# Closing the layer-1 neighbour sums: the partial sum is seeded into PSUM by an identity matmul, and ScalarE evacuates the finished chunks in place of VectorE

A Trainium2 kernel in raw Bass, reviewed for correctness before it was run.

## The reference

~~~python
import numpy as np
import jax
import jax.numpy as jnp
def _softmax(x, axis=-1):
    return jax.nn.softmax(x, axis=axis)
def _gelu(x):
    return jax.nn.gelu(x, approximate=True)
def _silu(x):
    return jax.nn.silu(x)
def _sigmoid(x):
    return jax.nn.sigmoid(x)
def _layernorm(x, axis=-1, eps=1e-05):
    m = jnp.mean(x, axis=axis, keepdims=True)
    v = jnp.var(x, axis=axis, keepdims=True)
    return (x - m) / jnp.sqrt(v + eps)
def _scatter_add(tgt, idx, src, axis=0):
    return tgt.at[idx].add(src)
def _segment_sum(src, seg, n):
    return jax.ops.segment_sum(src, seg, n)
kernel_name = 'mk_gnn_resnorm_d4_gnn_r16_69f51c'
def setup_inputs(seed: int=0):
    np.random.seed(seed)
    _w = jnp.asarray
    def _rec_inputs():
        import jax
        import jax.numpy as jnp
        _gk = jax.random.key(seed)
        x = -0.0003713 + 1 * jax.random.normal(jax.random.fold_in(_gk, 1), (6250, 128), jnp.float32)
        _s = jax.random.randint(jax.random.fold_in(_gk, 2), (100000,), 0, 6250, jnp.int32)
        _d = jax.random.randint(jax.random.fold_in(_gk, 3), (100000,), 0, 6250, jnp.int32)
        _loop = jnp.arange(6250, dtype=jnp.int32)
        src = jnp.concatenate([_s, _d, _loop])
        dst = jnp.concatenate([_d, _s, _loop])
        _o = jnp.argsort(dst, stable=True)
        src = src[_o]
        dst = dst[_o]
        edge_attr_16 = 0.000254156 + 0.999948 * jax.random.normal(jax.random.fold_in(_gk, 11), (206250, 16), jnp.float32)
        return (x, src, dst, edge_attr_16)
    x, src, dst, edge_attr_16 = _rec_inputs()
    def _L0_gnn_setup():
        import jax, jax.numpy as jnp
        import numpy as np
        N_NODES = 6250
        N_EDGES = 50000
        D_IN = 128
        D_OUT = 128
        E_DIM = 16
        key = jax.random.key(seed)
        k1, k2, k3, k4, k5 = jax.random.split(key, 5)
        x = jax.random.normal(k1, (N_NODES, D_IN), dtype=jnp.float32)
        edge_index = jax.random.randint(k2, (2, N_EDGES), 0, N_NODES, dtype=jnp.int64)
        edge_attr = jax.random.normal(k3, (N_EDGES, E_DIM), dtype=jnp.float32)
        W = jax.random.uniform(k4, (D_IN, D_OUT), dtype=jnp.float32, minval=-1.0, maxval=1.0) * float(np.sqrt(6.0 / (D_IN + D_OUT)))
        edge_w = jax.random.uniform(k5, (E_DIM, D_OUT), dtype=jnp.float32, minval=-1.0, maxval=1.0) * float(np.sqrt(6.0 / (E_DIM + D_OUT)))
        b = jnp.zeros((D_OUT,), dtype=jnp.float32)
        return {'x': x, 'edge_index': edge_index, 'edge_attr': edge_attr, 'W': W, 'edge_w': edge_w, 'b': b}
    _L0_gnn_all = _L0_gnn_setup()
    _L0_gnn_in = {k: v for k, v in _L0_gnn_all.items() if k in ('W', 'edge_w', 'b')}
    del _L0_gnn_all
    def _L1_gnn_setup():
        import jax, jax.numpy as jnp
        import numpy as np
        N_NODES = 3125
        N_EDGES = 37500
        D = 128
        H = 128
        key = jax.random.key(seed)
        k1, k2, k3, k4 = jax.random.split(key, 4)
        x = jax.random.normal(k1, (N_NODES, D), dtype=jnp.float32)
        edge_index = jax.random.randint(k2, (2, N_EDGES), 0, N_NODES, dtype=jnp.int64)
        scale = 1.0 / np.sqrt(D)
        W_l = jax.random.normal(k3, (H, D), dtype=jnp.float32) * scale
        b_l = jnp.zeros((H,), dtype=jnp.float32)
        W_r = jax.random.normal(k4, (H, D), dtype=jnp.float32) * scale
        return {'x': x, 'edge_index': edge_index, 'W_l': W_l, 'b_l': b_l, 'W_r': W_r}
    _L1_gnn_all = _L1_gnn_setup()
    _L1_gnn_in = {k: v for k, v in _L1_gnn_all.items() if k in ('W_l', 'b_l', 'W_r')}
    del _L1_gnn_all
    def _L2_gnn_setup():
        import jax, jax.numpy as jnp
        import numpy as np
        EPS = 1e-06
        key = jax.random.key(seed)
        k1, k2, k3 = jax.random.split(key, 3)
        N, E, CIN, COUT = (3125, 50000, 128, 128)
        x = jax.random.normal(k1, (N, CIN), dtype=jnp.float32)
        edge_index = jax.random.randint(k2, (2, E), 0, N, dtype=jnp.int64)
        limit = float(np.sqrt(6.0 / (CIN + COUT)))
        weight = jax.random.uniform(k3, (CIN, COUT), minval=-limit, maxval=limit, dtype=jnp.float32)
        bias = jnp.zeros((COUT,), dtype=jnp.float32)
        return {'x': x, 'edge_index': edge_index, 'weight': weight, 'bias': bias}
    _L2_gnn_all = _L2_gnn_setup()
    _L2_gnn_in = {k: v for k, v in _L2_gnn_all.items() if k in ('weight', 'bias')}
    del _L2_gnn_all
    def _L3_gnn_setup():
        import jax, jax.numpy as jnp
        import numpy as np
        N_NODES = 6250
        N_EDGES = 100000
        D_IN = 128
        D_HID = 128
        BN_EPS = 1e-05
        key = jax.random.key(seed)
        ks = jax.random.split(key, 8)
        x = jax.random.normal(ks[0], (N_NODES, D_IN), dtype=jnp.float32)
        edge_index = jax.random.randint(ks[1], (2, N_EDGES), 0, N_NODES, dtype=jnp.int64)
        sw = 1.0 / np.sqrt(D_IN)
        gcn_w = jax.random.normal(ks[2], (D_IN, D_HID), dtype=jnp.float32) * sw
        lin_w = jax.random.normal(ks[3], (D_IN, D_HID), dtype=jnp.float32) * sw
        gate_w = jax.random.normal(ks[4], (D_HID, D_HID), dtype=jnp.float32) * sw
        return {'x': x, 'edge_index': edge_index, 'gcn_w': gcn_w, 'gcn_b': jnp.zeros((D_HID,), jnp.float32), 'lin_w': lin_w, 'lin_b': jnp.zeros((D_HID,), jnp.float32), 'gate_w': gate_w, 'gate_b': jnp.zeros((D_HID,), jnp.float32), 'bn_gamma': jnp.ones((D_HID,), jnp.float32), 'bn_beta': jnp.zeros((D_HID,), jnp.float32)}
    _L3_gnn_all = _L3_gnn_setup()
    _L3_gnn_in = {k: v for k, v in _L3_gnn_all.items() if k in ('gcn_w', 'gcn_b', 'lin_w', 'lin_b', 'gate_w', 'gate_b', 'bn_gamma', 'bn_beta')}
    del _L3_gnn_all
    return {'x': x, 'src': src, 'dst': dst, 'edge_attr_16': edge_attr_16, 'L0_gnn_W': _L0_gnn_in['W'], 'L0_gnn_edge_w': _L0_gnn_in['edge_w'], 'L0_gnn_b': _L0_gnn_in['b'], 'L1_gnn_W_l': _L1_gnn_in['W_l'], 'L1_gnn_b_l': _L1_gnn_in['b_l'], 'L1_gnn_W_r': _L1_gnn_in['W_r'], 'L2_gnn_weight': _L2_gnn_in['weight'], 'L2_gnn_bias': _L2_gnn_in['bias'], 'L3_gnn_gcn_w': _L3_gnn_in['gcn_w'], 'L3_gnn_gcn_b': _L3_gnn_in['gcn_b'], 'L3_gnn_lin_w': _L3_gnn_in['lin_w'], 'L3_gnn_lin_b': _L3_gnn_in['lin_b'], 'L3_gnn_gate_w': _L3_gnn_in['gate_w'], 'L3_gnn_gate_b': _L3_gnn_in['gate_b'], 'L3_gnn_bn_gamma': _L3_gnn_in['bn_gamma'], 'L3_gnn_bn_beta': _L3_gnn_in['bn_beta']}
def reference(x, src, dst, edge_attr_16, L0_gnn_W, L0_gnn_edge_w, L0_gnn_b, L1_gnn_W_l, L1_gnn_b_l, L1_gnn_W_r, L2_gnn_weight, L2_gnn_bias, L3_gnn_gcn_w, L3_gnn_gcn_b, L3_gnn_lin_w, L3_gnn_lin_b, L3_gnn_gate_w, L3_gnn_gate_b, L3_gnn_bn_gamma, L3_gnn_bn_beta):
    import jax
    import jax.numpy as jnp
    def _L0_gnn_ref(x, edge_index, edge_attr, W, edge_w, b):
        import jax, jax.numpy as jnp
        import numpy as np
        N_NODES = 6250
        N_EDGES = 50000
        D_IN = 128
        D_OUT = 128
        E_DIM = 16
        src, dst = (edge_index[0], edge_index[1])
        xw = x @ W
        ew = edge_attr @ edge_w
        msg = xw[src] * ew
        out = jax.ops.segment_sum(msg, dst, num_segments=x.shape[0])
        out = out + b
        return out
    def _L1_gnn_ref(x, edge_index, W_l, b_l, W_r):
        import jax, jax.numpy as jnp
        import numpy as np
        N_NODES = 3125
        N_EDGES = 37500
        D = 128
        H = 128
        src = edge_index[0]
        dst = edge_index[1]
        n = x.shape[0]
        msgs = x[src]
        agg_sum = jax.ops.segment_sum(msgs, dst, num_segments=n)
        deg = jax.ops.segment_sum(jnp.ones((src.shape[0],), dtype=x.dtype), dst, num_segments=n)
        agg = agg_sum / jnp.maximum(deg, 1.0)[:, None]
        out = agg @ W_l.T + b_l + x @ W_r.T
        return out
    def _L2_gnn_ref(x, edge_index, weight, bias):
        import jax, jax.numpy as jnp
        import numpy as np
        EPS = 1e-06
        N = x.shape[0]
        src, dst = (edge_index[0], edge_index[1])
        ones = jnp.ones(src.shape, dtype=x.dtype)
        src_deg = jax.ops.segment_sum(ones, src, num_segments=N)
        dst_deg = jax.ops.segment_sum(ones, dst, num_segments=N)
        src_inv = jax.lax.rsqrt(src_deg + EPS)
        dst_inv = jax.lax.rsqrt(dst_deg + EPS)
        edge_norm = src_inv[src] * dst_inv[dst]
        msg = x[src] * edge_norm[:, None]
        aggregated = jax.ops.segment_sum(msg, dst, num_segments=N)
        return aggregated @ weight + bias
    def _L3_gnn_ref(x, edge_index, gcn_w, gcn_b, lin_w, lin_b, gate_w, gate_b, bn_gamma, bn_beta):
        import jax, jax.numpy as jnp
        import numpy as np
        N_NODES = 6250
        N_EDGES = 100000
        D_IN = 128
        D_HID = 128
        BN_EPS = 1e-05
        N = x.shape[0]
        loop = jnp.arange(N, dtype=edge_index.dtype)
        src = jnp.concatenate([edge_index[0], loop])
        dst = jnp.concatenate([edge_index[1], loop])
        deg = jax.ops.segment_sum(jnp.ones(src.shape, x.dtype), dst, num_segments=N)
        dinv = jax.lax.rsqrt(jnp.maximum(deg, 1e-12))
        norm = dinv[src] * dinv[dst]
        h = x @ gcn_w
        msg = h[src] * norm[:, None]
        z = jax.ops.segment_sum(msg, dst, num_segments=N) + gcn_b
        z = jnp.tanh(z)
        g = jax.nn.sigmoid(z @ gate_w + gate_b)
        xl = x @ lin_w + lin_b
        out = jax.nn.relu((1.0 - g) * xl + g * z)
        mean = out.mean(axis=0)
        var = out.var(axis=0)
        out = (out - mean) * jax.lax.rsqrt(var + BN_EPS) * bn_gamma + bn_beta
        return out
    edge_index = jnp.stack([src, dst])
    x = _layernorm(x + _L0_gnn_ref(x, edge_index, edge_attr_16, L0_gnn_W, L0_gnn_edge_w, L0_gnn_b), axis=-1)
    x = _layernorm(x + _L1_gnn_ref(x, edge_index, L1_gnn_W_l, L1_gnn_b_l, L1_gnn_W_r), axis=-1)
    x = _layernorm(x + _L2_gnn_ref(x, edge_index, L2_gnn_weight, L2_gnn_bias), axis=-1)
    x = _layernorm(x + _L3_gnn_ref(x, edge_index, L3_gnn_gcn_w, L3_gnn_gcn_b, L3_gnn_lin_w, L3_gnn_lin_b, L3_gnn_gate_w, L3_gnn_gate_b, L3_gnn_bn_gamma, L3_gnn_bn_beta), axis=-1)
    return x
_drawn_inputs = setup_inputs
def setup_inputs(seed=0):
    import zlib
    import numpy as np
    out = dict(_drawn_inputs(seed))
    spreads = {'L0_gnn_b': (0.0, 0.1),
     'L1_gnn_b_l': (0.0, 0.1),
     'L2_gnn_bias': (0.0, 0.1),
     'L3_gnn_gcn_b': (0.0, 0.1),
     'L3_gnn_lin_b': (0.0, 0.1),
     'L3_gnn_gate_b': (0.0, 0.636),
     'L3_gnn_bn_gamma': (1.0, 0.2),
     'L3_gnn_bn_beta': (0.0, 0.1)}
    factors = {}
    for name, (base, spread) in spreads.items():
        noise = np.random.default_rng([zlib.crc32(name.encode()), seed]).standard_normal(out[name].shape)
        drawn = base * np.exp(spread * noise) if base else spread * noise
        out[name] = jnp.asarray(drawn.astype(out[name].dtype))
    for name, factor in factors.items():
        out[name] = (out[name] * factor).astype(out[name].dtype)
    return out
~~~

## The kernel before

This version passed the check below.

Parts that the change does not touch are left out, as marked.

~~~python
from contextlib import ExitStack
import concourse.bass as bass
from concourse import mybir
F32 = mybir.dt.float32
F16 = mybir.dt.float16
I32 = mybir.dt.int32
ALU = mybir.AluOpType
ACT = mybir.ActivationFunctionType
AX = mybir.AxisListType
N = 6250
E = 206250
D = 128
ED = 16
P = 128
NB = -(-N // P)
NP = NB * P
T8 = 8
SN = 32
NH = 2 * max(-(-E // (2 * T8 * P)), NP // (2 * SN) + 1)
NI = NH // 2
T = NH * T8
WIN = 64
NA = NP // SN
NPR = SN // 2
KW = 2 * NB
GP = 4
GA = NPR // GP
AW = GP * KW
SL = 128
BL = P // NPR
NPB = -(-NP // (2 * P))
QE = 512
QN = T * P // QE
FE = 16
FN = QE // FE
NG = 4
LAG = 5
HS = 3
FW = 256
ET = -(-E // P)
FAR = 16384
YW = NP + WIN
BT = 7
NT = NB // BT
CH = 16
CN = CH * SN
NPAIR = NP // (2 * CN)
TAIL = NP - 2 * NPAIR * CN
SCALE = 1024.0
LAST = N - (NB - 1) * P
NCH = 2 * NPAIR + 1
HALF_B = 25
LATE = {"turned_x": 0, "lin": 4, "linear_x": 9, "turned_z": 17, "gate": 26}
LATE_TAIL = {"turned_x": 0, "lin": 9, "linear_x": 18, "turned_z": 36, "gate": 47}
XT_CUTS = [0, 1, 3, 5, NT]
CB = CN // P
TURNS = [(NT + 1 - s) // 2 for s in range(2)]
CHJ = 14
CD = CHJ * SN
NCK = NA // CHJ
GB = 3
NG1 = 15
LB = GB * NG1
NL = NB - LB
JB = 8
RING = 4
REDO_ROWS = 3 + 3 * NT
REDO_WALK = REDO_ROWS + 5 * NT + 2 * NT + 2
NJOB = NH - 2
EARLY = range(LAG + 4, 81, 2)
# ... lines 71 to 80 left out
MADE_AT = adjacency_steps()
MADE = [[j for j in range(NA) if MADE_AT[j] == n] for n in range(NH)]
SLOTS_AT = {MADE_AT[BL * b] - 3: b for b in range(NPB)}
ALL_MADE = MADE_AT[NA - 1]
LAST_SLOTS = MADE_AT[BL * (NPB - 1)] - 3
# ... lines 86 to 114 left out
FOLDS, TURNS_X, LINS, SUMS, DONE = in_loop_jobs()
assert all(LB - 4 <= done <= LB for done in DONE) and NB - LB + 4 <= JB
KEPT = 2
FRESH = KEPT + 1 + RING
JOB_AT = {n: i for i, n in enumerate(sorted(SUMS))}
STEP_OF = {g: n for n, g in FOLDS.items()}
TURN_OF = {g: n for n, g in TURNS_X.items()}
assert all(LINS_AT + 3 <= TURN_OF[g + 1] + 3 for LINS_AT, g in LINS.items() if g + 1 < NG1)
def evacs(n):
    return sum(1 for jobs in (FOLDS, TURNS_X, LINS, SUMS) for at in jobs if at <= n)
def build(nc, xT_d, x_d, ea_d, src_d, dst_d, next_d, edges_d, firstq_d, first16_d, half_d, w_d, vec_d, out_d):
    ctx = ExitStack()
    with ctx:
        def sb(name, shape, dt=F32):
            return ctx.enter_context(nc.sbuf_tensor(name, shape, dt))
        def sem(name):
            return ctx.enter_context(nc.semaphore(name))
        xw_d = nc.dram_tensor("xw", [NP, D], F32, kind="Internal").ap()
        at_d = nc.dram_tensor("at", [NA, P, NB * SN], F16, kind="Internal").ap()
        first_d = nc.dram_tensor("first_edges", [NPB * P, 1], I32, kind="Internal").ap()
        deg_d = nc.dram_tensor("node_degrees", [NPB * 2 * P], F32, kind="Internal").ap()
# ... lines 136 to 144 left out
        BIG = sb("big", [P, 2 * CH * NB * SN], F16)
# ... lines 146 to 247 left out
        rows_d = nc.dram_tensor("rows", [NP, 2 * D], F16, kind="Internal").ap()
# ... lines 249 to 257 left out
        PB = ctx.enter_context(nc.psum_tensor("pb", [P, 8, 512], F32))
# ... lines 259 to 304 left out
        S = sems("dense_", "main evac lin y stats")
# ... lines 306 to 319 left out
        LAST_BANK = (0, 1, 4, 5)
        def needs(q):
            return -(-min((CB * q + CB) * P, NP) // CD)
        parts_v = [parts[:, k] for k in range(2)]
        parts_of = {1: parts_v, 2: [parts_x[:, k] for k in range(2)], 3: parts_v}
        at_v = [a.rearrange("p (c h d) -> p c h d", h=NB, d=SN) for a in at]
        Y_OF = {1: x, 2: y, 3: x}
        WGT = {1: W_L1, 2: W_L2, 3: W_GCN}
        DST_SCALE = {1: scale_l1, 2: dst_l2, 3: dst_l3}
        ON_SCALE = {2: on_l2, 3: on_l3}
# ... lines 330 to 349 left out
        def last_piece_in(eng, c):
# ... lines 351 to 354 left out
            eng.dma_start(room[:, 0:CHJ * size * SN].rearrange("p (h n) -> p h n", h=CHJ),
                          at_d[CHJ * c:CHJ * c + CHJ, :, DONE[c] * SN:NB * SN].rearrange("h p n -> p h n")).then_inc(came, 16)
        def blocks(a, t):
            return a[:, bass.ds(t * BT, BT), :]
        def width(j):
            return min(CB, NB - CB * (j % NCH))
        def rows_of_chunk(a, j):
            q = j % NCH
            return a[:, CB * q:CB * q + width(j)]
        def chunk_load(sp, j, b0, b1, done):
            q, c, nh = j % NCH, j % 2, width(j) * P // SN
            sp.dma_start(at[c].rearrange("p (h n) -> p h n", h=CH)[:, 0:nh, b0 * SN:b1 * SN],
                         at_d[CH * q:CH * q + nh, :, b0 * SN:b1 * SN].rearrange("h p n -> p h n")).then_inc(done, 16)
        def chunk_in(sp, j):
            chunk_load(sp, j, 0, HALF_B, s_at[j % 2][0])
# ... lines 370 to 376 left out
        POOL_ALL = 2 + 6 * 2 * NPAIR
# ... lines 378 to 383 left out
        def general_sync(sp, k, g_off):
            g = s_g[k]
            before = max(k - 1, 0)
            with sp.If(g_off > 0):
# ... lines 388 to 392 left out
                else:
# ... lines 394 to 401 left out
                    for part_of in range(2):
                        sp.dma_start(rows_d[:, part_of * D:part_of * D + D].rearrange("(b p) f -> p b f", p=P), parts_of[k][part_of]).then_inc(g["table"], 16)
                with sp.Fori(0, NH) as n:
                    sp.wait_ge(g["used"], before * NH + n)
# ... lines 406 to 426 left out
        def general_pe(pe, k):
# ... lines 428 to 464 left out
            if k > 0:
                with pe.Fori(0, NB) as b:
                    pe.wait_ge(g["block"], before * NB + b + 1)
                    pe.wait_ge(g["lin"], before * NB + b)
                    nc.tensor.matmul(PB[:, 4, 0:D], g_block, wts[:, WGT[k], :], start=True, stop=True).then_inc(g["mm"], 1)
            pe.wait_ge(g["done"], before + 1)
            if k >= 2:
# ... lines 472 to 536 left out
        def _(sp):
            sp.dma_start(firstq_i, firstq_d.broadcast_to([P, QN])).then_inc(s_in["firsts"], 16)
            sp.dma_start(wts[:, W_L0, :], w_d[W_L0]).then_inc(s_in["w0"], 16)
            for part_of in range(4):
                c0, c1 = XT_CUTS[part_of] * BT * P, XT_CUTS[part_of + 1] * BT * P
                sp.dma_start(xT[:, c0:c1], xT_d[:, c0:c1]).then_inc(s_in[f"xT{part_of}"], 16)
            sp.dma_start(wts[:, 1:7, :], w_d[1:7].rearrange("w k n -> k w n")).then_inc(s_in["w"], 16)
            with nc.allow_non_contiguous_dma(reason="128 numbers, once"):
# ... lines 545 to 592 left out
            for c in range(FRESH, NCK):
                sp.wait_ge(s_piece, c - RING)
                last_piece_in(sp, c)
            sp.wait_ge(s_msg, 2 * NH)
# ... lines 597 to 600 left out
            sp.wait_ge(s_part, NG1)
            sp.wait_ge(s_jev, evacs(NH))
            sp.wait_ge(s_piece, KEPT)
            chunk_in(sp, 0)
            sp.wait_ge(s_add, NH)
            sp.wait_ge(s_piece, NCK)
            g_off = off(sp)
            with sp.If(g_off > 0):
# ... lines 609 to 633 left out
        def _(pool):
# ... lines 635 to 648 left out
            nc.gpsimd.memset(eps_ln[:, 3:4], 0.0)
            nc.gpsimd.iota(valid[:, :], [[0, 1]], base=0, channel_multiplier=1, allow_small_or_imprecise_dtypes=True).then_inc(s_const, 1)
            pool.wait_ge(s_q, 1)
            pool.sem_inc(s_seen, 1)
# ... lines 653 to 682 left out
            for q in range(NCH):
# ... lines 684 to 686 left out
                if q >= 2:
                    pool.wait_ge(s_w2["lo"], q - 1)
                nc.gpsimd.tensor_tensor(xs_c[q % 2][:, 0:nb, :], here, src_l2[:, CB * q:CB * q + nb].unsqueeze(2).broadcast_to([P, nb, D]), ALU.mult).then_inc(s_w2["xs"], 1)
                pool.wait_ge(s_w2["xs"], q + 1)
                nc.gpsimd.tensor_tensor(here, here, vecs[:, B_L2, :].unsqueeze(1).broadcast_to([P, min(CB, NB - CB * q), D]), ALU.add).then_inc(s_w2["yb"], 1)
            g_off = off(pool)
            for k in range(4):
# ... lines 694 to 724 left out
        def _(v):
# ... lines 726 to 748 left out
            v.wait_ge(s_const, 3)
            nc.vector.tensor_copy(ident16[:, :], ident[:, :]).then_inc(s_tab, 1)
            nc.vector.tensor_copy(cols[:, 0:P], cols_pf[:, :])
            nc.vector.tensor_copy(cols[:, P:P + KW], cols_key[:, :]).then_inc(s_tab, 1)
# ... lines 753 to 798 left out
            def job_out(m):
                bank = job_bank(m)
                if m in FOLDS:
                    g = FOLDS[m]
                    if g == 0:
                        v.wait_ge(s_in["x"], 32)
                        v.wait_ge(s_in["vecs"], 16)
                    nc.vector.tensor_tensor(group(x, g), group(x, g), bank[:, 0:GB * P].rearrange("p (b f) -> p b f", f=D), ALU.add).then_inc(s_jev, 1)
                elif m in TURNS_X:
                    nc.vector.tensor_copy(xnT_g, bank[:, 0:GB * P]).then_inc(s_jev, 1)
                elif m in LINS:
                    g = LINS[m]
                    nc.vector.tensor_tensor(group(x, g), bank[:, 0:GB * P].rearrange("p (b f) -> p b f", f=D), vecs[:, B_L1, :].unsqueeze(1).broadcast_to([P, GB, D]), ALU.add).then_inc(s_jev, 1)
                elif m in SUMS:
                    c, b, _ = SUMS[m]
                    here = acc[:, CD * c:CD * c + CD]
                    if b == 0:
                        nc.vector.tensor_copy(here, bank).then_inc(s_jev, 1)
                    else:
                        v.wait_ge(s_jev, evacs(m) - 1)
                        nc.vector.tensor_tensor(here, here, bank, ALU.add).then_inc(s_jev, 1)
            def fold_shift(n):
                if n - 5 in FOLDS:
# ... lines 822 to 825 left out
            def fold_stats(n):
                if n - 2 in FOLDS:
                    g = FOLDS[n - 2]
                    v.wait_ge(s_jev, evacs(n - 2))
                    if g > 0:
                        v.wait_ge(s_fst, 2 * g)
# ... lines 832 to 844 left out
                if n - 6 in FOLDS:
                    g = FOLDS[n - 6]
                    v.wait_ge(s_fhi, g + 1)
                    nc.vector.scalar_tensor_tensor(out=group(parts_v[1], g), in0=xn_g, scalar=SCALE, in1=group(parts_v[0], g), op0=ALU.mult, op1=ALU.subtract).then_inc(s_part, 1)
            def degree_counts(counts):
                out_deg, in_deg = counts[:, 0, :], counts[:, 1, :]
# ... lines 851 to 853 left out
                nc.vector.tensor_scalar(roots[:, 2, :], in_deg, 1.0, 1e-12, ALU.add, ALU.max).then_inc(s_deg["root"], 1)
            def degree_scales(turn):
                v.wait_ge(s_deg["col"], 4 * turn + 1)
                nc.vector.reciprocal(scale_l1, scale_l1).then_inc(s_deg["col"], 1)
                v.wait_ge(s_deg["root"], 9 * turn + 4)
                nc.vector.reciprocal(roots, roots).then_inc(s_deg["root"], 1)
                v.wait_ge(s_deg["root"], 9 * turn + 5)
                nc.vector.tensor_scalar(src_l2, roots[:, 0, :], SCALE, None, ALU.mult).then_inc(s_deg["root"], 1)
                nc.vector.tensor_scalar(dst_l2, roots[:, 1, :], 1 / SCALE, None, ALU.mult).then_inc(s_deg["root"], 1)
                nc.vector.tensor_scalar(src_l3, roots[:, 2, :], SCALE, None, ALU.mult).then_inc(s_deg["root"], 1)
                nc.vector.tensor_scalar(dst_l3, roots[:, 2, :], 1 / SCALE, None, ALU.mult).then_inc(s_deg["root"], 1)
                v.wait_ge(s_deg["root"], 9 * turn + 9)
                for on, scale in ((on_l2, dst_l2), (on_l3, dst_l3)):
                    nc.vector.tensor_scalar(on, scale, on_f[:, 0:1], None, ALU.mult).then_inc(s_deg["col"], 1)
                v.wait_ge(s_deg["col"], 4 * turn + 4)
            window_hot(0)
            for n in range(NH):
# ... lines 871 to 918 left out
                    v.wait_ge(s_off, 10)
                    nc.vector.tensor_copy(off_i[:, :], off_f[:, :]).then_inc(s_off, 1)
                    nc.vector.tensor_scalar(on_f[:, :], off_f[:, :], -1.0, 1.0, ALU.mult, ALU.add).then_inc(s_off, 1)
                elif n == ALL_MADE + 9:
                    v.wait_ge(s_degin, 16)
                    degree_counts(fast_deg)
                elif n == ALL_MADE + 12:
                    v.wait_ge(s_off, 12)
                    degree_scales(0)
            window_add(NH - 1)
            last4 = x[:, LB:NB, :]
            v.wait_ge(s_lpe, 1)
            nc.vector.tensor_tensor(last4, last4, PB[:, 2, 0:NL * P].rearrange("p (b f) -> p b f", f=D), ALU.add).then_inc(s_lx, 1)
            v.wait_ge(s_lx, 1)
            for b in range(NL):
                last = nc.vector.bn_stats(stats[:, 1, b, :], x[:, LB + b, :])
            last.then_inc(s_lx, 1)
            v.wait_ge(s_lx, 2)
            for b in range(NL):
                last = nc.vector.bn_aggr(mean_var[:, LB + b, :], stats[:, 1, b, :])
            last.then_inc(s_lx, 1)
            v.wait_ge(s_lact, 1)
            nc.vector.reciprocal(rstd[:, LB:NB], rstd[:, LB:NB]).then_inc(s_lx, 1)
            v.wait_ge(s_lx, 4)
            nc.vector.scalar_tensor_tensor(out=shift[:, LB:NB], in0=mean_var[:, LB:NB, 0], scalar=-1.0, in1=rstd[:, LB:NB], op0=ALU.mult, op1=ALU.mult).then_inc(s_lx, 1)
            v.wait_ge(s_lact, 3)
            nc.vector.scalar_tensor_tensor(out=parts_v[1][:, LB:NB, :], in0=xn_l, scalar=SCALE, in1=parts_v[0][:, LB:NB, :], op0=ALU.mult, op1=ALU.subtract).then_inc(s_part, 1)
            v.wait_ge(s_lpe, 3)
            nc.vector.tensor_tensor(last4, PB[:, 2, 0:NL * P].rearrange("p (b f) -> p b f", f=D), vecs[:, B_L1, :].unsqueeze(1).broadcast_to([P, NL, D]), ALU.add).then_inc(s_lx, 1)
            v.wait_ge(s_lx, 6)
            def sum_out(i):
                here = acc[:, CD * i:CD * i + CD]
                v.wait_ge(s_piece, i + 1)
                nc.vector.tensor_tensor(here, here, PB[:, LAST_BANK[i % 4], 0:CD], ALU.add).then_inc(s_acc, 1)
            def y_out(q):
                nb = min(CB, NB - CB * q)
                v.wait_ge(s_ylin, q + 1)
                for b in range(nb):
                    row = x[:, CB * q + b, :]
                    last = nc.vector.scalar_tensor_tensor(out=row, in0=PB[:, 2 + q % 2, b * P:b * P + P], scalar=scale_l1[:, CB * q + b:CB * q + b + 1], in1=row, op0=ALU.mult, op1=ALU.add)
                last.then_inc(s_y, 1)
            def y_stats(q):
                nb = min(CB, NB - CB * q)
                v.wait_ge(s_y, q + 1)
                if q >= 2:
                    v.wait_ge(s_yst, 2 * q - 2)
                for b in range(nb):
                    last = nc.vector.bn_stats(stats[:, q % 2, b, :], x[:, CB * q + b, :])
                last.then_inc(s_yst, 1)
                v.wait_ge(s_yst, 2 * q + 1)
                for b in range(nb):
                    last = nc.vector.bn_aggr(mean_var[:, CB * q + b, :], stats[:, q % 2, b, :])
                last.then_inc(s_yst, 1)
            def chunk(a, q):
                return a[:, CB * q:min(CB * q + CB, NB)]
            def y_norm(q):
                v.wait_ge(s_w2["sqrt"], q + 1)
                nc.vector.reciprocal(chunk(rstd, q), chunk(rstd, q)).then_inc(s_w2["norm"], 1)
                v.wait_ge(s_w2["norm"], 2 * q + 1)
                nc.vector.scalar_tensor_tensor(out=chunk(shift, q), in0=chunk(mean_var, q)[:, :, 0], scalar=-1.0, in1=chunk(rstd, q), op0=ALU.mult, op1=ALU.mult).then_inc(s_w2["norm"], 1)
            def y_low(q):
                nb = min(CB, NB - CB * q)
                v.wait_ge(s_w2["hi"], q + 1)
                nc.vector.tensor_tensor(chunk(parts_of[2][1], q), xs_c[q % 2][:, 0:nb, :], chunk(parts_of[2][0], q), ALU.subtract).then_inc(s_w2["lo"], 1)
            def turn(q):
                for step_of, behind in ((y_out, 0), (y_stats, 1), (y_norm, 2), (y_low, 4)):
                    if 0 <= q - behind < NCH:
                        step_of(q - behind)
            q = 0
            for i in range(NCK):
                sum_out(i)
                while q < NCH and needs(q) <= i:
                    turn(q)
                    q += 1
            while q < NCH + 4:
                turn(q)
                q += 1
            def redo_stats(done):
                for t in range(NT):
                    for b in range(BT):
                        last = nc.vector.bn_stats(stats[:, t % 2, b, :], x[:, t * BT + b, :])
                    last.then_inc(s_redo["dve"], 1)
                    v.wait_ge(s_redo["dve"], done + 2 * t + 1)
                    for b in range(BT):
                        last = nc.vector.bn_aggr(mean_var[:, t * BT + b, :], stats[:, t % 2, b, :])
                    last.then_inc(s_redo["dve"], 1)
                    v.wait_ge(s_redo["dve"], done + 2 * t + 2)
            g_off = off(v)
            v.wait_ge(s_yst, 2 * NCH)
            v.wait_ge(s_w2["lo"], NCH)
            v.wait_ge(s_w2["yb"], NCH)
            with v.If(g_off > 0):
                nc.vector.memset(x[:, NB - 1, :], 0.0).then_inc(s_redo["dve"], 1)
                v.wait_ge(s_redo["x"], 32)
                for t in range(NT):
                    nc.vector.tensor_tensor(blocks(x, t), blocks(x, t), vecs[:, B_L0, :].unsqueeze(1).broadcast_to([P, BT, D]), ALU.add).then_inc(s_redo["dve"], 1)
                v.wait_ge(s_redo["dve"], 1 + NT)
            general_dve(v, 0, g_off)
            with v.If(g_off > 0):
                redo_stats(1 + NT)
                v.wait_ge(s_redo["act"], 1)
                nc.vector.reciprocal(rstd[:, :], rstd[:, :]).then_inc(s_redo["dve"], 1)
                v.wait_ge(s_redo["dve"], REDO_ROWS - 1)
                nc.vector.scalar_tensor_tensor(out=shift[:, :], in0=mean_var[:, :, 0], scalar=-1.0, in1=rstd[:, :], op0=ALU.mult, op1=ALU.mult).then_inc(s_redo["dve"], 1)
                for t in range(NT):
                    at_t = REDO_ROWS + 5 * t
                    v.wait_ge(s_redo["act"], 2 + 2 * t)
# ... lines 1026 to 1030 left out
                    v.wait_ge(s_redo["act"], 3 + 2 * t)
                    nc.vector.tensor_tensor(blocks(parts_v[1], t), xs[0], blocks(parts_v[0], t), ALU.subtract).then_inc(s_redo["dve"], 1)
                    v.wait_ge(s_redo["pe"], 2 + 2 * t)
                    for q, nb in ((0, 4), (1, BT - 4)):
# ... lines 1035 to 1056 left out
            for j in range(NCH):
# ... lines 1058 to 1071 left out
                v.wait_ge(s_w3["sqrt"], j + 1)
                nc.vector.reciprocal(rstd[:, here], rstd[:, here]).then_inc(s_w3["norm"], 1)
                v.wait_ge(s_w3["norm"], 2 * j + 1)
                nc.vector.scalar_tensor_tensor(out=shift[:, here], in0=mean_var[:, here, 0], scalar=-1.0, in1=rstd[:, here], op0=ALU.mult, op1=ALU.mult).then_inc(s_w3["norm"], 1)
                v.wait_ge(s_w3["xn"], j + 1)
                if j >= 2:
                    v.wait_ge(s_w3["lo"], j - 1)
                nc.vector.tensor_tensor(xs_c[j % 2][:, 0:nb, :], y[:, here, :], src_l3[:, here].unsqueeze(2).broadcast_to([P, nb, D]), ALU.mult).then_inc(s_w3["xs"], 1)
                v.wait_ge(s_w3["hi"], j + 1)
                nc.vector.tensor_tensor(parts_of[3][1][:, here, :], xs_c[j % 2][:, 0:nb, :], parts_of[3][0][:, here, :], ALU.subtract).then_inc(s_w3["lo"], 1)
            v.wait_ge(S["main"], NCH)
            for t in range(NT):
# ... lines 1084 to 1219 left out
        def _(pe):
# ... lines 1221 to 1245 left out
            def job_bank_free(m):
                if evacs(m) > 0:
                    pe.wait_ge(s_jev, evacs(m))
            def job(n):
                bank = job_bank(n)
# ... lines 1251 to 1261 left out
                elif n in LINS:
                    pe.wait_ge(s_jev, evacs(TURN_OF[LINS[n]]))
                    for b in range(GB):
                        nc.tensor.matmul(bank[:, b * P:b * P + P], xnT_g[:, b * P:b * P + P], wts[:, W_R1, :], start=True, stop=False)
                        nc.tensor.matmul(bank[:, b * P:b * P + P], xnT_g[:, b * P:b * P + P], ident[:, :], start=False, stop=True)
                elif n in SUMS:
                    c, b0, size = SUMS[n]
                    i = JOB_AT[n]
                    pe.wait_ge(s_part, -(-(b0 + size) // GB))
                    pe.wait_ge(s_ring[i % RING], 16 * (i // RING + 1))
                    a_piece = piece_of(i % RING, size).rearrange("p h (b d) -> p h b d", d=SN)
# ... lines 1273 to 1295 left out
            for n in range(NH):
# ... lines 1297 to 1307 left out
                for t in range(T8):
                    last = nc.tensor.matmul(PB[:, 2 + n % 2, 0:WIN], msg[:, T8 * (n % 2) + t, :], hot_win[:, T8 * (n % 2) + t, :], start=(t == 0), stop=(t == T8 - 1))
                last.then_inc(s_pe, 1)
                for j in MADE[n][:1]:
                    a_products(j, 1)
                    if j > 0:
                        out_degrees(j - 1)
                for j in MADE[n][1:]:
                    a_products(j, 0)
                if n == ALL_MADE + 1:
                    out_degrees(NA - 1)
                if n in SLOTS_AT:
                    turn_slots(n, SLOTS_AT[n])
                job(n)
                for j in MADE[n][1:]:
                    a_products(j, 1)
                    out_degrees(j - 1)
                if n == ALL_MADE + 5:
                    pe.wait_ge(s_off, 7)
                    nc.tensor.matmul(PB[:, 6, 0:3 + NG1], ones[:, :], flags[:, :], start=True, stop=True).then_inc(s_off, 1)
            pe.wait_ge(s_add, NH)
            job_bank_free(NH)
            for b in range(NL):
                last = nc.tensor.transpose(PB[:, 2, b * P:b * P + P], yT[:, (LB + b) * P:(LB + b + 1) * P], ident[:, :])
            last.then_inc(s_lpe, 1)
            def last_products(c, b0, b1):
                room, came, count = last_room(c)
                bank = PB[:, LAST_BANK[c % 4], 0:CD]
                pe.wait_ge(s_part, NG1 + int(b1 > LB))
                pe.wait_ge(came, count)
                if c >= 4 and b0 == DONE[c]:
                    pe.wait_ge(s_acc, c - 3)
                a_piece = room[:, 0:CHJ * (NB - DONE[c]) * SN].rearrange("p (h n) -> p h n", h=CHJ).rearrange("p h (b d) -> p h b d", d=SN)
                for b in range(b0, b1):
                    for part_of in range(2):
                        last = nc.tensor.matmul(bank, parts_v[part_of][:, b, :], a_piece[:, :, b - DONE[c], :], start=(b == DONE[c] and part_of == 0), stop=(b == NB - 1 and part_of == 1))
                if b1 == NB:
                    last.then_inc(s_piece, 1)
            def y_linear(q):
                nb = min(CB, NB - CB * q)
                pe.wait_ge(s_acc, needs(q))
                if q >= 2:
                    pe.wait_ge(s_y, q - 1)
                for b in range(nb):
                    at_b = (CB * q + b) * P
                    last = nc.tensor.matmul(PB[:, 2 + q % 2, b * P:b * P + P], acc[:, at_b:at_b + P], wts[:, W_L1, :], start=True, stop=True)
                last.then_inc(s_ylin, 1)
            pe.wait_ge(s_msg, 2 * NH)
            pe.wait_ge(s_aev, 2 * NA)
            for c in range(4):
                if DONE[c] < LB:
                    last_products(c, DONE[c], LB)
            pe.wait_ge(s_lact, 2)
            for b in range(NL):
                last = nc.tensor.transpose(PB[:, 3, b * P:b * P + P], xn_l[:, b, :], ident[:, :])
            last.then_inc(s_lpe, 1)
            pe.wait_ge(s_lact, 4)
            for b in range(NL):
                nc.tensor.matmul(PB[:, 2, b * P:b * P + P], xnT_l[:, b * P:b * P + P], wts[:, W_R1, :], start=True, stop=False)
                last = nc.tensor.matmul(PB[:, 2, b * P:b * P + P], xnT_l[:, b * P:b * P + P], ident[:, :], start=False, stop=True)
            last.then_inc(s_lpe, 1)
            q = 0
            for c in range(NCK):
                last_products(c, LB if c < 4 else DONE[c], NB)
                while q < NCH and needs(q) <= c:
                    if q == 0:
                        pe.wait_ge(s_lx, 6)
                    y_linear(q)
                    q += 1
            while q < NCH:
                y_linear(q)
                q += 1
            g_off = off(pe)
            with pe.If(g_off > 0):
                pe.wait_ge(s_y, NCH)
                general_pe(pe, 0)
                for t in range(NT):
                    pe.wait_ge(s_redo["act"], 2 + 2 * t)
                    for b in range(BT):
                        last = nc.tensor.transpose(PB[:, 2 + b // 4, b % 4 * P:b % 4 * P + P], xn[0][:, b, :], ident[:, :])
                    last.then_inc(s_redo["pe"], 1)
                    pe.wait_ge(s_redo["dve"], REDO_ROWS + 5 * t + 2)
# ... lines 1390 to 1394 left out
                general_pe(pe, 2)
            pe.wait_ge(s_acc, NCK)
            def main(j, between):
                k, q, c, nb = 2 + j // NCH, j % NCH, j % 2, width(j)
# ... lines 1399 to 1484 left out
            nc.tensor.matmul(PB[:, 0, 0:D], ones[:, :], lane_rows[:, 0, :], start=True, stop=False)
            nc.tensor.matmul(PB[:, 0, 0:D], ones[:, :], lane_rows[:, 1, :], start=False, stop=True).then_inc(s_bn_pe, 1)
            pe.wait_ge(s_bn, 12)
            nc.tensor.matmul(PB[:, 1, 0:D], ones[:, :], twice_1[:, 0, :], start=True, stop=False)
            nc.tensor.matmul(PB[:, 1, 0:D], ones[:, :], twice_1[:, 1, :], start=False, stop=True).then_inc(s_bn_pe, 1)
            def shift_row(t):
                pe.wait_ge(s_bn, 16)
# ... lines 1492 to 1501 left out
        def _(act):
            for t in range(NT):
                for q, nb in ((0, 4), (1, BT - 4)):
                    act.wait_ge(s_rowxw, 2 * t + q + 1)
                    if t >= 4 and q == 0:
                        act.wait_ge(s_rowst[t % 4], 16 * (t // 4))
                    nc.scalar.copy(xwS[:, T8 * (t % 4) + 4 * q:T8 * (t % 4) + 4 * q + nb, :], PB[:, 2 * (t % 2) + q, 0:nb * P].rearrange("p (b n) -> p b n", n=P)).then_inc(s_rowev, 1)
            for h in range(4):
                act.wait_ge(s_rowst[h], 16 * ((NT + 3 - h) // 4))
# ... lines 1511 to 1526 left out
            for n in range(NH):
# ... lines 1528 to 1535 left out
                if n in SLOTS_AT:
                    b = SLOTS_AT[n]
                    act.wait_ge(s_tp, b + 1)
                    if b >= 3:
                        act.wait_ge(s_hot, BL * (b - 2))
                    nc.scalar.copy(lokeyT[:, b % 3, :], job_bank(n)[:, 0:2 * P]).then_inc(s_lk, 1)
                if n == ALL_MADE + 10:
                    act.wait_ge(s_deg["root"], 3)
                    nc.scalar.activation(roots, roots, ACT.Sqrt).then_inc(s_deg["root"], 1)
                if n - 4 in FOLDS:
                    g = FOLDS[n - 4]
                    act.wait_ge(s_fst, 2 * g + 2)
                    nc.scalar.activation(rstd[:, GB * g:GB * g + GB], mean_var[:, GB * g:GB * g + GB, 1], ACT.Sqrt, bias=eps_ln[:, 1:2]).then_inc(s_fsq, 1)
                if n - 5 in FOLDS:
                    g = FOLDS[n - 5]
                    act.wait_ge(s_frs, 2 * g + 2)
                    if g > 0:
                        act.wait_ge(s_pe, TURN_OF[g - 1] + 3)
                        act.wait_ge(s_part, g)
                    for b in range(GB):
                        last = nc.scalar.activation(xn_g[:, b, :], x[:, GB * g + b, :], ACT.Identity, scale=rstd[:, GB * g + b:GB * g + b + 1], bias=shift[:, GB * g + b:GB * g + b + 1])
                    last.then_inc(s_fxn, 1)
                    act.wait_ge(s_fxn, g + 1)
                    nc.scalar.activation(group(parts_v[0], g), xn_g, ACT.Copy, scale=SCALE).then_inc(s_fhi, 1)
            for h in range(2):
                act.wait_ge(s_ast[h], 16 * (NA // 2))
            act.wait_ge(s_lx, 3)
            nc.scalar.activation(rstd[:, LB:NB], mean_var[:, LB:NB, 1], ACT.Sqrt, bias=eps_ln[:, 1:2]).then_inc(s_lact, 1)
            act.wait_ge(s_lx, 5)
            for b in range(NL):
                last = nc.scalar.activation(xn_l[:, b, :], x[:, LB + b, :], ACT.Identity, scale=rstd[:, LB + b:LB + b + 1], bias=shift[:, LB + b:LB + b + 1])
            last.then_inc(s_lact, 1)
            act.wait_ge(s_lact, 2)
            nc.scalar.activation(parts_v[0][:, LB:NB, :], xn_l, ACT.Copy, scale=SCALE).then_inc(s_lact, 1)
            act.wait_ge(s_lpe, 2)
            nc.scalar.copy(xnT_l, PB[:, 3, 0:NL * P]).then_inc(s_lact, 1)
            for at_turn in range(NCH + 2):
                q = at_turn
                if q < NCH:
                    here = slice(CB * q, min(CB * q + CB, NB))
                    act.wait_ge(s_yst, 2 * q + 2)
                    nc.scalar.activation(rstd[:, here], mean_var[:, here, 1], ACT.Sqrt, bias=eps_ln[:, 1:2]).then_inc(s_w2["sqrt"], 1)
                q = at_turn - 1
                if 0 <= q < NCH:
                    act.wait_ge(s_w2["norm"], 2 * q + 2)
                    for b in range(CB * q, min(CB * q + CB, NB)):
                        last = nc.scalar.activation(y[:, b, :], x[:, b, :], ACT.Identity, scale=rstd[:, b:b + 1], bias=shift[:, b:b + 1])
                    last.then_inc(s_w2["xn"], 1)
                q = at_turn - 2
                if 0 <= q < NCH:
                    nb = min(CB, NB - CB * q)
                    act.wait_ge(s_w2["xs"], q + 1)
                    nc.scalar.copy(parts_of[2][0][:, CB * q:CB * q + nb, :], xs_c[q % 2][:, 0:nb, :]).then_inc(s_w2["hi"], 1)
            def rows(k, t, s, p):
                Wk = s_walk[k]
                act.wait_ge(Wk[f"st{s}"], 16 * p)
                for b in range(BT):
                    last = nc.scalar.activation(xn[s][:, b, :], x[:, bass.ds(t * BT + b, 1), :].rearrange("p o f -> p (o f)"), ACT.Identity,
                                                scale=rstd[:, bass.ds(t * BT + b, 1)], bias=shift[:, bass.ds(t * BT + b, 1)])
                last.then_inc(Wk[f"xn{s}"], 1)
            g_off = off(act)
            with act.If(g_off > 0):
                act.wait_ge(s_redo["dve"], REDO_ROWS - 2)
                nc.scalar.activation(rstd[:, :], mean_var[:, :, 1], ACT.Sqrt, bias=eps_ln[:, 1:2]).then_inc(s_redo["act"], 1)
                for t in range(NT):
                    act.wait_ge(s_redo["dve"], REDO_ROWS + 5 * t)
                    for b in range(t * BT, t * BT + BT):
                        last = nc.scalar.activation(xn[0][:, b - t * BT, :], x[:, b, :], ACT.Identity, scale=rstd[:, b:b + 1], bias=shift[:, b:b + 1])
                    last.then_inc(s_redo["act"], 1)
                    act.wait_ge(s_redo["dve"], REDO_ROWS + 5 * t + 1)
                    nc.scalar.copy(blocks(parts_v[0], t), xs[0]).then_inc(s_redo["act"], 1)
                act.wait_ge(s_deg["root"], 12)
                nc.scalar.activation(roots, roots, ACT.Sqrt).then_inc(s_deg["root"], 1)
# ... lines 1609 to 1611 left out
                for t in range(NT):
# ... lines 1613 to 1615 left out
                    act.wait_ge(s_redo["dve"], REDO_WALK + 3 * t + 1)
                    nc.scalar.copy(blocks(parts_of[2][0], t), xs[0]).then_inc(s_redo["act"], 1)
            def evac(j):
                c, n = j % 2, width(j) * P
                act.wait_ge(S["main"], j + 1)
                if j >= 2:
                    act.wait_ge(S["lin"], j - 1)
                nc.scalar.copy(aggT[c][:, 0:n], PB[:, c, 0:n]).then_inc(S["evac"], 1)
            def root(j):
                here = slice(CB * j, min(CB * j + CB, NB))
                act.wait_ge(S["stats"], 2 * j + 2)
                nc.scalar.activation(rstd[:, here], mean_var[:, here, 1], ACT.Sqrt, bias=eps_ln[:, 1:2]).then_inc(s_w3["sqrt"], 1)
            def normed(j):
                act.wait_ge(s_w3["norm"], 2 * j + 2)
# ... lines 1630 to 1632 left out
            def high(j):
                act.wait_ge(s_w3["xs"], j + 1)
                nc.scalar.copy(rows_of_chunk(parts_of[3][0], j), xs_c[j % 2][:, 0:width(j), :]).then_inc(s_w3["hi"], 1)
            for j in range(NCH - 1):
                evac(j)
# ... lines 1638 to 1645 left out
            def x_turned(r):
# ... lines 1647 to 1649 left out
                if r >= 2:
                    act.wait_ge(s_gated["gate"], r - 1)
                nc.scalar.copy(zT[c][:, 0:n], PB[:, 2 + c, 0:n]).then_inc(s_gated["x3s"], 1)
            def tanh(r):
                j = NCH + r
# ... lines 1655 to 1657 left out
            def z_turned(r):
# ... lines 1659 to 1661 left out
                act.wait_ge(s_gated["linx"], r + 1)
                nc.scalar.copy(zT[c][:, 0:n], PB[:, 2 + c, 0:n]).then_inc(s_gated["zts"], 1)
            def sigmoid(r):
                j = NCH + r
# ... lines 1666 to 1733 left out
def kernel(**inputs):
# ... lines 1735 to 1738 left out
    ins = [nc.dram_tensor(n, a.shape, mybir.dt.from_np(a.dtype), kind="ExternalInput").ap() for n, a in arrays.items()]
    out = nc.dram_tensor("out", (N, D), F32, kind="ExternalOutput").ap()
# ... lines 1741 to 1744 left out
~~~

## The change

The tail of layer 1 used to add each of the 14 finished PSUM chunks to `acc` on VectorE, the engine that also does the residual, the statistics and the low parts. Here TensorE first puts the partial sum from `acc` into the bank with an identity matmul and accumulates the remaining products on top. The bank then holds the full sum, and ScalarE copies it back to `acc`. The copies are spread over ScalarE's normalisation turns, two chunks ahead, which leaves VectorE a plain loop of `turn(q)`.

~~~diff
--- before.py
+++ after.py
@@ -945,12 +945,8 @@
             nc.vector.scalar_tensor_tensor(out=parts_v[1][:, LB:NB, :], in0=xn_l, scalar=SCALE, in1=parts_v[0][:, LB:NB, :], op0=ALU.mult, op1=ALU.subtract).then_inc(s_part, 1)
             v.wait_ge(s_lpe, 3)
             nc.vector.tensor_tensor(last4, PB[:, 2, 0:NL * P].rearrange("p (b f) -> p b f", f=D), vecs[:, B_L1, :].unsqueeze(1).broadcast_to([P, NL, D]), ALU.add).then_inc(s_lx, 1)
             v.wait_ge(s_lx, 6)
-            def sum_out(i):
-                here = acc[:, CD * i:CD * i + CD]
-                v.wait_ge(s_piece, i + 1)
-                nc.vector.tensor_tensor(here, here, PB[:, LAST_BANK[i % 4], 0:CD], ALU.add).then_inc(s_acc, 1)
             def y_out(q):
                 nb = min(CB, NB - CB * q)
                 v.wait_ge(s_ylin, q + 1)
                 for b in range(nb):
@@ -983,17 +979,10 @@
             def turn(q):
                 for step_of, behind in ((y_out, 0), (y_stats, 1), (y_norm, 2), (y_low, 4)):
                     if 0 <= q - behind < NCH:
                         step_of(q - behind)
-            q = 0
-            for i in range(NCK):
-                sum_out(i)
-                while q < NCH and needs(q) <= i:
-                    turn(q)
-                    q += 1
-            while q < NCH + 4:
+            for q in range(NCH + 4):
                 turn(q)
-                q += 1
             def redo_stats(done):
                 for t in range(NT):
                     for b in range(BT):
                         last = nc.vector.bn_stats(stats[:, t % 2, b, :], x[:, t * BT + b, :])
@@ -1334,14 +1323,16 @@
                 room, came, count = last_room(c)
                 bank = PB[:, LAST_BANK[c % 4], 0:CD]
                 pe.wait_ge(s_part, NG1 + int(b1 > LB))
                 pe.wait_ge(came, count)
-                if c >= 4 and b0 == DONE[c]:
-                    pe.wait_ge(s_acc, c - 3)
+                if c >= 4 or b1 == LB:
+                    if c >= 4:
+                        pe.wait_ge(s_acc, c - 3)
+                    nc.tensor.matmul(bank, ident[:, :], acc[:, CD * c:CD * c + CD], start=True, stop=False)
                 a_piece = room[:, 0:CHJ * (NB - DONE[c]) * SN].rearrange("p (h n) -> p h n", h=CHJ).rearrange("p h (b d) -> p h b d", d=SN)
                 for b in range(b0, b1):
                     for part_of in range(2):
-                        last = nc.tensor.matmul(bank, parts_v[part_of][:, b, :], a_piece[:, :, b - DONE[c], :], start=(b == DONE[c] and part_of == 0), stop=(b == NB - 1 and part_of == 1))
+                        last = nc.tensor.matmul(bank, parts_v[part_of][:, b, :], a_piece[:, :, b - DONE[c], :], start=False, stop=(b == NB - 1 and part_of == 1))
                 if b1 == NB:
                     last.then_inc(s_piece, 1)
             def y_linear(q):
                 nb = min(CB, NB - CB * q)
@@ -1353,11 +1344,11 @@
                     last = nc.tensor.matmul(PB[:, 2 + q % 2, b * P:b * P + P], acc[:, at_b:at_b + P], wts[:, W_L1, :], start=True, stop=True)
                 last.then_inc(s_ylin, 1)
             pe.wait_ge(s_msg, 2 * NH)
             pe.wait_ge(s_aev, 2 * NA)
+            pe.wait_ge(s_jev, evacs(NH))
             for c in range(4):
-                if DONE[c] < LB:
-                    last_products(c, DONE[c], LB)
+                last_products(c, DONE[c], LB)
             pe.wait_ge(s_lact, 2)
             for b in range(NL):
                 last = nc.tensor.transpose(PB[:, 3, b * P:b * P + P], xn_l[:, b, :], ident[:, :])
             last.then_inc(s_lpe, 1)
@@ -1568,9 +1559,16 @@
             act.wait_ge(s_lact, 2)
             nc.scalar.activation(parts_v[0][:, LB:NB, :], xn_l, ACT.Copy, scale=SCALE).then_inc(s_lact, 1)
             act.wait_ge(s_lpe, 2)
             nc.scalar.copy(xnT_l, PB[:, 3, 0:NL * P]).then_inc(s_lact, 1)
+            def sum_out(c):
+                act.wait_ge(s_piece, c + 1)
+                nc.scalar.copy(acc[:, CD * c:CD * c + CD], PB[:, LAST_BANK[c % 4], 0:CD]).then_inc(s_acc, 1)
+            sum_out(0)
+            sum_out(1)
             for at_turn in range(NCH + 2):
+                if at_turn + 2 < NCK:
+                    sum_out(at_turn + 2)
                 q = at_turn
                 if q < NCH:
                     here = slice(CB * q, min(CB * q + CB, NB))
                     act.wait_ge(s_yst, 2 * q + 2)
~~~

## The check

The check is the build for the chip, then a run in the instruction-level simulator with its race detector on. The run must end, and the outputs must be finite and agree with the reference within bounds. The ways it can end:

A. it passes
B. a data race: two accesses to the same memory (SBUF, PSUM or DRAM) that nothing orders, a PSUM bank conflict among them
C. a semaphore race: a wait that different increments can meet, or an increment or clear that is not ordered with a wait and can change what the wait sees
D. deadlock or hang: instructions wait on each other for ever, whether the build finds the cycle, the simulator stops, or the run times out
E. NaN or inf turns up in an output or on the way
F. wrong values: finite, but they differ from the reference by more than the check allows
G. a read of memory that was never written or still holds another tile's data, or an access out of bounds
H. the build refuses the kernel: no space, an operand or instruction that the hardware rules do not allow, or a check of the builder such as low-precision accumulation
I. the chip stops the program with an error

## The review, before the run

**Constants.** NB=49, NP=6272, CB=4, NCH=13, CD=448, NCK=14, LB=45, NL=4. `needs(q)` for q=0..12 is 2, 3, 4, 5, 6, 7, 8, 10, 11, 12, 13, 14, 14. It jumps by two at q=7: chunk 6 ends at column 3584 = 8·448, and chunk 7 ends at 4096, which needs ten pieces.

**PSUM groups.** For c<4 the first call (`b1 == LB`) issues the identity matmul with `start=True`. The second call has `b1 == NB`, skips the seed and continues with `start=False`. For c>=4 the single call seeds. Each bank therefore gets one start per chunk. When `DONE[c] == LB` the first call issues only the seed, and the unset `last` is never touched. Other work's matmuls between the two calls go to banks 2 and 3, and the calls of the other three chunks go to banks of their own, so they cannot clear this chunk's bits. Safe.

**Bank reuse.** Chunk c takes the bank of c-4 after `pe.wait_ge(s_acc, c - 3)`, which is the ScalarE copy of c-4. ScalarE reads a bank only after `act.wait_ge(s_piece, c + 1)`. Safe.

**acc.** VectorE's in-loop writes are ordered before the seed by `pe.wait_ge(s_jev, evacs(NH))`. ScalarE overwrites a chunk after `s_piece`, which comes after the seed's read. `y_linear` reads after `s_acc`. No race found.

**Numerics.** The seed and the products carry the same scale, and accumulation is fp32. The seed replaces one fp32 add. Safe.

**Counts.** `sum_out` runs 2 + 12 = 14 times, so the final `pe.wait_ge(s_acc, NCK)` matches in total. What remains is the order in which ScalarE issues them.

**Least trusted place: ScalarE's fixed lead of two.** The Trainium skill's "Trainium Architecture — The Big Picture" says each engine runs its own instruction stream and synchronises only through semaphores. A blocking wait on ScalarE therefore delays every later `sum_out`.

In turn t ScalarE issues `sum_out(t + 2)`, which makes `s_acc` t+3. It then blocks on `act.wait_ge(s_yst, 2 * q + 2)` with q=t, the end of `y_stats(t)`. VectorE runs `y_stats(t)` inside `turn(t+1)`, after `y_out(t+1)`, because the tuple lists `(y_out, 0)` first. `y_out(t+1)` waits for `s_ylin` t+2, and `y_linear(t+1)` waits for `needs(t+1)` in `s_acc`. Progress therefore requires needs(t+1) <= t+3.

- t=0..5: needs is 3, 4, 5, 6, 7, 8 and `s_acc` is 3, 4, 5, 6, 7, 8. This holds with nothing to spare.
- t=6: needs(7) is 10 and `s_acc` is 9. This fails.

The closed cycle at t=6:
- ScalarE has finished `sum_out(8)` and waits for `s_yst >= 14`.
- VectorE is in `turn(7)`, in `y_out(7)`, waiting for `s_ylin >= 8`.
- TensorE has done `last_products(9)` and `last_products(10)`, whose waits of 6 and 7 are met. It then stops in `y_linear(7)` at `pe.wait_ge(s_acc, needs(q))` with 10.
- The tenth increment is `sum_out(9)`, which ScalarE issues only in turn 7.

No other engine increments `s_acc` in the visible code. The removed version put `sum_out` on VectorE and ran `turn(q)` only once `needs(q) <= i`, so it followed the jump. A lead of three would satisfy the inequality at every turn.

**Earlier stops.** Before the loop, PE's `s_lact` 4, ScalarE's `s_lpe` 2 and VectorE's `s_lpe` 3 are all met by work issued ahead of any wait for `s_acc`. `y_norm` and `y_low` wait on ScalarE turns already passed. Operand forms match existing ones: fp32 `ident` as a matmul operand, and a ScalarE copy out of PSUM. No build refusal is visible.

Chances: A 3%, B 2%, C 1%, D 91%, E 0.5%, F 1%, G 0.5%, H 1%, I 0%.

Forecast: D

## The result

The version deadlocked.

~~~text
DeadlockException: Deadlock detected!
simulate(): machine quiescent with 21 timeline(s) still parked — deadlock:
  core 0 I-13700: parked on SemWait { wait: SyncWait { sync_type: semaphore, id: 172, ant_name: Some("l1_linear"), wait_mode: sem_ge_imm, wait_value: Some(8), wait_reg: None }, receive_overhead_ns: 7 }
  core 0 I-13701: parked on DeviceAcquire { device: Engine { engine: DVE, component: WAIT_STAGE }, role: OTHER, parts: DeviceParts { mask: 65535, mode: 0 } }
  core 0 I-13702: parked on DeviceAcquire { device: Engine { engine: DVE, component: WAIT_STAGE }, role: OTHER, parts: DeviceParts { mask: 65535, mode: 0 } }
  core 0 I-13703: parked on DeviceAcquire { device: Engine { engine: DVE, component: WAIT_STAGE }, role: OTHER, parts: DeviceParts { mask: 65535, mode: 0 } }
  core 0 I-13705: parked on DeviceAcquire { device: Engine { engine: DVE, component: WAIT_STAGE }, role: OTHER, parts: DeviceParts { mask: 65535, mode: 0 } }
  core 0 I-25641: parked on SemWait { wait: SyncWait { sync_type: semaphore, id: 171, ant_name: Some("last_acc_added"), wait_mode: sem_ge_imm, wait_value: Some(10), wait_reg: None }, receive_overhead_ns: 12 }
  core 0 I-31172: parked on SemWait { wait: SyncWait { sync_type: semaphore, id: 174, ant_name: Some("l1_stats"), wait_mode: sem_ge_imm, wait_value: Some(14), wait_reg: None }, receive_overhead_ns: 8 }
  core 0 I-31174: parked on DeviceAcquire { device: Engine { engine: Activation, component: WAIT_STAGE }, role: OTHER, parts: DeviceParts { mask: 65535, mode: 0 } }
  core 0 I-31175: parked on DeviceAcquire { device: Engine { engine: Activation, component: WAIT_STAGE }, role: OTHER, parts: DeviceParts { mask: 65535, mode: 0 } }
  core 0 I-31176: parked on DeviceAcquire { device: Engine { engine: Activation, component: WAIT_STAGE }, role: OTHER, parts: DeviceParts { mask: 65535, mode: 0 } }
  core 0 I-31177: parked on DeviceAcquire { device: Engine { engine: Activation, component: WAIT_STAGE }, role: OTHER, parts: DeviceParts { mask: 65535, mode: 0 } }
  core 0 I-31179: parked on DeviceAcquire { device: Engine { engine: Activation, component: WAIT_STAGE }, role: OTHER, parts: DeviceParts { mask: 65535, mode: 0 } }
  core 0 I-31181: parked on DeviceAcquire { device: Engine { engine: Activation, component: WAIT_STAGE }, role: OTHER, parts: DeviceParts { mask: 65535, mode: 0 } }
  core 0 I-31183: parked on DeviceAcquire { device: Engine { engine: Activation, component: WAIT_STAGE }, role: OTHER, parts: DeviceParts { mask: 65535, mode: 0 } }
[cut]
~~~

## The repair

A later version passed the same check. Against the failing version:

~~~diff
--- before.py
+++ after.py
@@ -1557,23 +1557,23 @@
                 last = nc.scalar.activation(xn_l[:, b, :], x[:, LB + b, :], ACT.Identity, scale=rstd[:, LB + b:LB + b + 1], bias=shift[:, LB + b:LB + b + 1])
             last.then_inc(s_lact, 1)
             act.wait_ge(s_lact, 2)
             nc.scalar.activation(parts_v[0][:, LB:NB, :], xn_l, ACT.Copy, scale=SCALE).then_inc(s_lact, 1)
             act.wait_ge(s_lpe, 2)
             nc.scalar.copy(xnT_l, PB[:, 3, 0:NL * P]).then_inc(s_lact, 1)
             def sum_out(c):
                 act.wait_ge(s_piece, c + 1)
                 nc.scalar.copy(acc[:, CD * c:CD * c + CD], PB[:, LAST_BANK[c % 4], 0:CD]).then_inc(s_acc, 1)
-            sum_out(0)
-            sum_out(1)
+            for c in range(3):
+                sum_out(c)
             for at_turn in range(NCH + 2):
-                if at_turn + 2 < NCK:
-                    sum_out(at_turn + 2)
+                if at_turn + 3 < NCK:
+                    sum_out(at_turn + 3)
                 q = at_turn
                 if q < NCH:
                     here = slice(CB * q, min(CB * q + CB, NB))
                     act.wait_ge(s_yst, 2 * q + 2)
                     nc.scalar.activation(rstd[:, here], mean_var[:, here, 1], ACT.Sqrt, bias=eps_ln[:, 1:2]).then_inc(s_w2["sqrt"], 1)
                 q = at_turn - 1
                 if 0 <= q < NCH:
                     act.wait_ge(s_w2["norm"], 2 * q + 2)
                     for b in range(CB * q, min(CB * q + CB, NB)):
~~~

## Why

**The fault.** The change moved `sum_out` to ScalarE and gave it a fixed lead of two chunks: `sum_out(0)`, `sum_out(1)`, then `sum_out(at_turn + 2)` at the head of each turn. The number of chunks that TensorE needs for the next linear step does not grow evenly.

With `CD` = 448 and 512 nodes per full turn, `needs(q)` for q = 0 to 12 is 2, 3, 4, 5, 6, 7, 8, 10, 11, 12, 13, 14, 14. Chunk 6 ends at column 3584, exactly eight pieces. Chunk 7 ends at 4096, which takes ten.

**Code order on each engine.**
- ScalarE, `at_turn` 6: `sum_out(8)` comes first, then `act.wait_ge(s_yst, 2 * q + 2)` with q = 6. `sum_out(9)` stands after that wait, at the head of `at_turn` 7.
- VectorE, `turn(7)`: the tuple `((y_out, 0), (y_stats, 1), ...)` puts `y_out(7)` before `y_stats(6)`. Only `y_stats(6)` brings `s_yst` to 14.
- TensorE: `y_linear(7)` is issued after `last_products(10)`, because `needs(7) <= c` first holds at c = 10. It opens with `pe.wait_ge(s_acc, needs(q))`, a wait for 10.

**Who waits for whom.** Copies 0 to 8 make `s_acc` 9. ScalarE waits for `s_yst` 14. VectorE, in `y_out(7)`, waits for `s_ylin` 8. TensorE, in `y_linear(7)`, waits for `s_acc` 10. The tenth increment belongs to `sum_out(9)`, behind ScalarE's own wait. Piece 9 is already complete, so that copy is ready and merely not reached.

The message shows these three semaphore waits: `l1_linear` with 8, `last_acc_added` with 10 and `l1_stats` with 14. The declarations that bind these names to `s_ylin`, `s_acc` and `s_yst` are left out, but names and values fit. The DVE and Activation `WAIT_STAGE` entries that follow appear to be instructions queued behind the blocked ones.

In general ScalarE at turn t has raised `s_acc` to t + 3, and progress asks needs(t+1) <= t + 3. Turns 0 to 5 meet this with equality, and turn 6 asks 10 against 9. The passing version ran `sum_out` on VectorE and held back `turn(q)` until `needs(q) <= i`, so the jump did no harm.

**The repair.** `for c in range(3):` and `sum_out(at_turn + 3)` raise the lead to three. The condition becomes needs(t+1) <= min(t + 4, 14), which holds at every turn, with equality from turn 6 to turn 11. The two edits and the guard `at_turn + 3 < NCK` belong together: 3 early copies and 11 in the loop make 14, each chunk once.

The larger lead closes no cycle the other way. `sum_out(t + 3)` needs `last_products(t + 3)`, whose bank wait asks `s_acc` >= t. The `y_linear` calls ahead of it ask at most t + 2, when ScalarE has already supplied t + 3.

This cures the fault, since the copy now comes ahead of the wait that depended on it. The repair leaves the identity-matmul seed, the added `pe.wait_ge(s_jev, evacs(NH))` and VectorE's plain `turn(q)` loop as they were, and the version that keeps them passed.

**Not settled.** The message is cut, so the rest of the 21 parked timelines are not shown. Placing `y_stats` ahead of `y_out` might also break this cycle at a lead of two; not run.

## On a chip

The program would hang on a chip too: the cycle lies in the program order of three engines and no timing opens it. This rests on the code and on the Trainium skill, whose "Trainium Architecture — The Big Picture" describes separate instruction streams joined only by semaphores and whose "Debugging Trainium Hangs" lists unsatisfiable waits as a cause of hangs; no chip run is shown.

## The review in hindsight

The review was right in letter and in cause. The deciding step was to turn the fixed lead into an inequality, "Progress therefore requires needs(t+1) <= t+3.", and to test it on every turn, which gave "t=6: needs(7) is 10 and `s_acc` is 9." Its three predicted waits, 14 on `s_yst`, 8 on `s_ylin` and 10 on `s_acc`, are the values the tool printed.

Two details made this possible. It wrote out all thirteen values of `needs`, so the jump at q = 7 could be seen; the first seven values alone look like a steady lead of two. It also noticed that `y_out(t+1)` precedes `y_stats(t)` inside one VectorE turn, which moves the demand of the `s_yst` wait from needs(t) to needs(t+1). With those two calls the other way round, the `s_yst` wait taken by itself would ask only for needs(t).

Its remark that the total of 14 increments matches, so that only the order remained, was also sound. Its suggestion of a lead of three is the repair that passed.

## What to carry to other kernels

When a producer step moves to another engine, list the waits that now stand in front of each of its increments; a matching total says nothing about order. For a fixed lead between loops over pieces of different size, tabulate the demand for every trip with the real numbers, because the ceiling of a ratio can jump at places that the first trips do not show. Include the order of calls inside the consumer's turn, since one call placed ahead of another can raise the required lead by one. Equality on many trips in a row is a warning to check the rest.
